# A change to a kernel

A Trainium2 kernel in Tile for eight cores. Each change is traced through the code before it is run; then its result is given, and at the end why.

## The reference

~~~python
import numpy as np
import jax
import jax.numpy as jnp
def _softmax(x, axis=-1):
    return jax.nn.softmax(x, axis=axis)
def _gelu(x):
    return jax.nn.gelu(x, approximate=True)
def _silu(x):
    return jax.nn.silu(x)
def _sigmoid(x):
    return jax.nn.sigmoid(x)
def _layernorm(x, axis=-1, eps=1e-5):
    m = jnp.mean(x, axis=axis, keepdims=True)
    v = jnp.var(x, axis=axis, keepdims=True)
    return (x - m) / jnp.sqrt(v + eps)
def _scatter_add(tgt, idx, src, axis=0):
    return tgt.at[idx].add(src)
def _segment_sum(src, seg, n):
    return jax.ops.segment_sum(src, seg, n)
kernel_name = 'mk_adj_preln_d1_adj_512_4799a3'
def setup_float32(seed: int = 0):
    np.random.seed(seed)
    _w = jnp.asarray
    def _rec_inputs():
        import jax
        import jax.numpy as jnp
        _gk = jax.random.key(0)
        x = -0.0002928 + 1 * jax.random.normal(jax.random.fold_in(_gk, 1), (8192, 512), jnp.float32)
        _a = jax.random.bernoulli(jax.random.fold_in(_gk, 2), 0.000488281, (8192, 8192))
        _a = jnp.logical_or(_a, jnp.swapaxes(_a, -1, -2))
        _a = jnp.logical_or(_a, jnp.eye(8192, dtype=bool))
        _af = _a.astype(jnp.float32)
        _af = _af * jax.random.uniform(jax.random.fold_in(_gk, 3), (8192, 8192), jnp.float32, 0.05, 5.41998)
        adj = _af
        return x, adj
    x, adj = _rec_inputs()
    def _L0_gnn_setup():
        import jax, jax.numpy as jnp
        import numpy as np
        N = 8192
        D = 512
        EPS = 1e-12
        key = jax.random.key(0)
        k1, k2 = jax.random.split(key)
        cur = jax.random.normal(k1, (N, D), dtype=jnp.float32)
        incidence_m = jax.random.normal(k2, (N, N), dtype=jnp.float32)
        return {'cur': cur, 'incidence_m': incidence_m}
    _L0_gnn_all = _L0_gnn_setup()
    _L0_gnn_in = {k: v for k, v in _L0_gnn_all.items() if k in ()}
    del _L0_gnn_all
    return {
        "x": x,
        "adj": adj,
    }
def reference_float32(x, adj):
    import jax
    import jax.numpy as jnp
    def _L0_gnn_ref(cur, incidence_m):
        import jax, jax.numpy as jnp
        import numpy as np
        N = 8192
        D = 512
        EPS = 1e-12
        mask = incidence_m > 0
        head = jax.lax.stop_gradient(mask.astype(incidence_m.dtype))
        head = head / jnp.maximum(jnp.sqrt(jnp.sum(head * head, axis=-1, keepdims=True)), EPS)
        inc = incidence_m + head
        edge_fea = inc @ cur
        edge_degree = jnp.sum(inc, axis=-1, keepdims=True)
        return edge_fea / edge_degree
    h = jnp.maximum(_layernorm(x, axis=-1), 0.0)
    x = x + _L0_gnn_ref(h, adj)
    return x
_drawn_inputs = setup_float32
def setup_float32(seed=0):
    import zlib
    import numpy as np
    out = dict(_drawn_inputs(seed))
    spreads = {}
    factors = {}
    for name, (base, spread) in spreads.items():
        noise = np.random.default_rng([zlib.crc32(name.encode()), seed]).standard_normal(out[name].shape)
        drawn = base * np.exp(spread * noise) if base else spread * noise
        out[name] = jnp.asarray(drawn.astype(out[name].dtype))
    for name, factor in factors.items():
        out[name] = (out[name] * factor).astype(out[name].dtype)
    return out
def setup_inputs():
    return {k: jnp.asarray(v).astype(jnp.bfloat16) for k, v in setup_float32(0).items()}
def reference(**inputs):
    out = reference_float32(**{k: v.astype(jnp.float32) for k, v in inputs.items()})
    return jax.tree.map(lambda v: v.astype(jnp.bfloat16), out)
~~~

## The kernel

This version passes the check below.

~~~python
import itertools
import concourse.bass as bass
from concourse import mybir
AF = mybir.ActivationFunctionType
ALU = mybir.AluOpType
BF = mybir.dt.bfloat16
F16 = mybir.dt.float16
F32 = mybir.dt.float32
U32 = mybir.dt.uint32
ET = mybir.EngineType
GROUPS = [list(range(8))]
NB = 8
NX = 6
def input_shard_spec():
    return {
        "x": (("core_a", "core_b", "hbm"), None),
        "adj": (("core_a", "core_b", "hbm"), None),
    }
def kernel(tc, ins, outs):
    nc = tc.nc
    x, adj, out = ins["x"], ins["adj"], outs[0]
    adj_v = adj[:, :].rearrange("(i c t) (r q f) -> t q c i r f", i=4, c=32, t=8, r=8, q=4)
    out_v = out[:, :].rearrange("(r p t) d -> t p r d", r=8, p=128, t=8)
    x_v = x[:, :].rearrange("(p t) d -> p t d", p=128, t=8)
    with (
        tc.sbuf_pool(name="one", bufs=1) as one,
        tc.sbuf_pool(name="work", bufs=2) as wk,
        tc.psum_pool(name="ps", bufs=4) as pp,
    ):
        nc.scalar.preload_act_table_set("sqrt_and_others")
        xs = one.tile([128, 8, 512], BF, name="xs")
        A, S, SQ, RP, DEG, AT, PS = {}, {}, {}, {}, {}, {}, {}
        tiny = one.tile([128, 1], F32, name="tiny")
        nc.vector.memset(tiny[:], -1.1754944e-38)
        epsc = one.tile([128, 1], F32, name="epsc")
        nc.vector.memset(epsc[:], 1e-5)
        half = one.tile([128, 1], F32, name="half")
        nc.vector.memset(half[:], 4096.0)
        mark = one.tile([128, 1], F32, name="mark")
        Bq = one.tile([128, 128], BF, name="Bq")
        nc.gpsimd.memset(Bq[:], 1.0)
        for q in range(4):
            v = Bq[32 * q:32 * q + 32, :].rearrange("p (b i) -> p b i", b=4)
            nc.gpsimd.affine_select(out=v, in_=v, compare_op=ALU.is_equal, fill=0.0, base=0,
                                    pattern=[[0, 4], [-1, 32]], channel_multiplier=1)
        sel = one.tile([128, 2, 4], F32, name="sel")
        nc.vector.memset(sel[:], 0.0)
        for q in range(4):
            nc.vector.memset(sel[32 * q:32 * q + 32, :, q:q + 1], 1.0)
        Ht = [one.tile([128, 8, 512], BF, name=f"H{t}") for t in range(8)]
        def load(b, eng):
            if b not in A:
                A[b] = wk.tile([128, 4, 8, 256], BF, name="a", bufs=3)
            for i in range(4):
                for q in range(4):
                    eng.dma_start(out=A[b][32 * q:32 * q + 32, i], in_=adj_v[b, q, :, i])
        def flat(b, i):
            return A[b][:, i].rearrange("p r f -> p (r f)")
        def junk():
            return wk.tile([128, 2048], BF, name="junk", bufs=1)
        def sign(b, i, cnt):
            nc.scalar.activation(junk()[:], flat(b, i), AF.Sign, bias=tiny[:], accum_out=cnt[:, i:i + 1])
        def dve_count(b, i, cnt):
            j = wk.tile([128, 2048], BF, name="hd", bufs=3)
            nc.vector.tensor_scalar(out=j[:], in0=flat(b, i), scalar1=0.0, scalar2=0.0, op0=ALU.is_gt, op1=ALU.add,
                                    accum_out=cnt[:, i:i + 1])
            nc.vector.tensor_scalar(out=cnt[:, i:i + 1], in0=cnt[:, i:i + 1], scalar1=2.0, scalar2=-2048.0,
                                    op0=ALU.mult, op1=ALU.add)
        def count_mm(b, ch, i0=0, i1=4):
            pc = pp.tile([128, 4], F32, name="pc", bufs=2)
            nc.tensor.matmul(pc[:, i0:i1], Bq[:], ch[:, i0:i1], start=True, stop=True)
            if i0 == 0:
                SQ[b] = wk.tile([128, 4], F32, name="sq", bufs=3)
            nc.scalar.activation(SQ[b][:, i0:i1], pc[:, i0:i1], AF.Sqrt, bias=half[:], scale=0.5)
        def recip_s(b, i0=0, i1=4):
            if i0 == 0:
                S[b] = wk.tile([128, 4], F32, name="s", bufs=3)
            nc.vector.tensor_scalar(out=S[b][:, i0:i1], in0=SQ[b][:, i0:i1], scalar1=1e-12, scalar2=None, op0=ALU.max)
            nc.vector.reciprocal(S[b][:, i0:i1], S[b][:, i0:i1])
        def asum(b, i):
            if i == 0:
                RP[b] = wk.tile([128, 4], F32, name="rp", bufs=3)
            nc.scalar.activation(junk()[:], flat(b, i), AF.Copy, accum_out=RP[b][:, i:i + 1])
        HD = {}
        def part(b, i0, i1, m):
            return A[b][:, i0:i1].rearrange("p i r (c m e) -> p (i r) m c e", m=4, e=2)[:, :, m]
        def p_head(b, m, i0=0, i1=4):
            if (b, m) not in HD:
                HD[b, m] = wk.tile([128, 4, 8, 64], BF, name="hd", bufs=3)
            for i in range(i0, i1):
                nc.vector.tensor_scalar(out=HD[b, m][:, i].rearrange("p r (c e) -> p r c e", e=2), in0=part(b, i, i + 1, m), scalar1=0.0,
                                        scalar2=S[b][:, i:i + 1], op0=ALU.is_gt, op1=ALU.mult)
        def p_add(b, m, i0=0, i1=4):
            hd = HD[b, m][:, i0:i1].rearrange("p i r (c e) -> p (i r) c e", e=2)
            nc.vector.tensor_tensor(out=hd, in0=part(b, i0, i1, m), in1=hd, op=ALU.add)
        def p_tr(b, m, i0=0, i1=4):
            if (b, m) not in AT:
                AT[b, m] = wk.tile([128, 8, 128], U32, name="AT", bufs=9)
            nc.vector.transpose(out=AT[b, m][:].rearrange("p r (i c) -> p i r c", i=4)[:, i0:i1],
                                in_=HD[b, m][:, i0:i1].bitcast(U32))
        def mm(b, m, e, r, d0=0, d1=512):
            if b == 0:
                ps = PS.setdefault((0, 0), None) or pp.tile([128, 512], F32, name="ps", bufs=4)
                PS[0, 0] = ps
                ps = ps[:, d0:d1]
            else:
                if (b, d0) not in PS:
                    PS[b, d0] = pp.tile([128, 512], F32, name="ps", bufs=4)
                ps = PS[b, d0][:, :d1 - d0]
            w = AT[b, m][:, r, :].bitcast(BF).rearrange("p (i e) -> p i e", e=2)
            nc.tensor.matmul(ps, w[:, :, e], Ht[2 * m + e][:, r, d0:d1],
                             start=(m + e + r == 0 and (b > 0 or d0 == 0)), stop=(m == 3 and e == 1 and r == 7))
        def deg_prep(b):
            hl2 = wk.tile([128, 2, 4], BF, name="hl2")
            nc.vector.tensor_copy(out=hl2[:, 0, :], in_=RP[b][:])
            nc.vector.tensor_tensor(out=hl2[:, 1, :], in0=RP[b][:], in1=hl2[:, 0, :], op=ALU.subtract)
            return hl2
        def deg_mm(b, hl2):
            pd = pp.tile([128, 8], F32, name="pd", bufs=2)
            nc.tensor.matmul(pd[:], Bq[:], hl2[:].rearrange("p a b -> p (a b)"), start=True, stop=True)
            return pd[:].rearrange("p (a b) -> p a b", a=2)
        def deg_fin(b, pd):
            dj = wk.tile([128, 2, 4], F32, name="dj")
            d1 = wk.tile([128, 1], F32, name="d1")
            deg = wk.tile([128, 1], F32, name="deg")
            nc.vector.tensor_tensor_reduce(out=dj[:, 0, :], in0=SQ[b][:], in1=sel[:, 0, :],
                                           scale=1.0, scalar=0.0, op0=ALU.mult, op1=ALU.add, accum_out=d1[:])
            nc.vector.tensor_tensor_reduce(out=dj[:], in0=pd, in1=sel[:],
                                           scale=1.0, scalar=d1[:], op0=ALU.mult, op1=ALU.add, accum_out=deg[:])
            nc.vector.reciprocal(deg[:], deg[:])
            DEG[b] = deg
        def finish_mul(b, d0, d1):
            n = d1 - d0
            o = wk.tile([128, n], BF, name=f"o{n}")
            nc.vector.scalar_tensor_tensor(out=o[:], in0=PS[b, d0][:, :n], scalar=DEG[b][:], in1=xs[:, b, d0:d1],
                                           op0=ALU.mult, op1=ALU.add)
            return o
        def fin(b):
            o = finish_mul(b, 0, 512)
            recv = wk.tile([128, 8, 512], BF, name="recv")
            with tc.collective(replica_groups=GROUPS, sems=1, shared_outs=[recv[:]]) as cc:
                inc = cc.remote_dma_broadcast_einops(recv[:], o[:], remote_sem=cc.sems[0],
                                                     repeat="R p f -> S p R f")
                cc.wait_inc(cc.sems[0], inc, acquire=[recv[:]])
            (nc.sync if b >= 6 else nc.gpsimd).dma_start(out=out_v[b], in_=recv[:])
        with tc.manual_schedule(engines={ET.PE, ET.DVE, ET.Activation, ET.SP}):
            for m in range(0, NX, 2):
                nc.sync.dma_start(out=xs[:, m:m + 2, :], in_=x_v[:, m:m + 2, :])
            load(0, nc.sync)
            load(1, nc.sync)
            st = one.tile([128, 8, 6], F32, name="st")
            mv = one.tile([128, 8, 2], F32, name="mv")
            rstd = one.tile([128, 8], F32, name="rstd")
            nmr = one.tile([128, 8], F32, name="nmr")
            A[2] = wk.tile([128, 4, 8, 256], BF, name="a", bufs=3)
            a2 = A[2][:].rearrange("p i r f -> p (i r f)")
            hx = wk.tile([128, 6, 512], BF, name="recv")
            hl = ([hx[:, 0, :]] + [a2[:, 4096 * t + 1792:4096 * t + 2304] for t in range(2)]
                  + [hx[:, t, :] for t in range(1, 6)])
            ev, seq = [], itertools.count()
            def at(t, f, *args):
                ev.append((t, next(seq), f, args))
            def run(until=1e9):
                todo = sorted((v for v in ev if v[0] < until), key=lambda v: v[:2])
                ev[:] = [v for v in ev if v[0] >= until]
                for _, _, f, args in todo:
                    f(*args)
            CNT, HL2 = {}, {}
            def warm(n):
                PS[1, 0] = pp.tile([128, 512], F32, name="ps", bufs=4)
                for _ in range(n):
                    nc.tensor.matmul(PS[1, 0][:], Bq[:], xs[:, 0, :], start=True, stop=True)
            def do_sign(b, i, on_dve=False):
                if i == 0:
                    CNT[b] = wk.tile([128, 4], F16, name="cnt", bufs=3)
                with nc.allow_low_precision(reason="a count up to 2048 is exact in fp16"):
                    (dve_count if on_dve else sign)(b, i, CNT[b])
            def do_cmm(b, i0=0, i1=4):
                count_mm(b, CNT.pop(b), i0, i1)
            def do_deg_prep(b):
                HL2[b] = deg_prep(b)
            def do_deg(b):
                deg_fin(b, deg_mm(b, HL2.pop(b)))
            def piece(t, b, m):
                at(t, p_head, b, m)
                at(t + 2.2, p_add, b, m)
                at(t + 4.6, p_tr, b, m)
            def piece_now(t, b, m):
                at(t, p_head, b, m)
                at(t + 0.001, p_add, b, m)
                at(t + 0.002, p_tr, b, m)
            def ln_stats(lo, hi):
                for t in range(lo, hi):
                    nc.vector.bn_stats(out=st[:, t, :], in_=xs[:, t, :])
                for t in range(lo, hi):
                    nc.vector.bn_aggr(out=mv[:, t, :], in_=st[:, t, :])
            def ln_sqrt(lo, hi):
                nc.scalar.activation(rstd[:, lo:hi], mv[:, lo:hi, 1], AF.Sqrt, bias=epsc[:])
            def ln_recip(lo, hi):
                r = rstd[:, lo:hi]
                nc.vector.reciprocal(r, r)
                nc.vector.scalar_tensor_tensor(out=nmr[:, lo:hi], in0=mv[:, lo:hi, 0], scalar=-1.0, in1=r,
                                               op0=ALU.mult, op1=ALU.mult)
            def load_rest():
                nc.vector.memset(xs[:, NX:, 0:1], 0.0)
                nc.sync.dma_start(out=xs[:, NX:, :], in_=x_v[:, NX:, :])
            ln_stats(0, NX)
            do_sign(0, 0)
            ln_sqrt(0, NX)
            do_sign(0, 1, True)
            ln_recip(0, NX)
            for t in range(2):
                nc.vector.tensor_scalar(out=hl[t], in0=xs[:, t, :], scalar1=mv[:, t, 0:1],
                                        scalar2=rstd[:, t:t + 1], op0=ALU.subtract, op1=ALU.mult)
            for k, (m, b) in enumerate(((1, 1), (2, 0), (2, 1), (3, 0), (3, 1))):
                piece_now(35 + 3.6 * k, b, m)
            def mms(t, b, m, e):
                for r in range(8):
                    at(t + 0.263 * r, mm, b, m, e, r)
            for m in range(4):
                for b in range(2):
                    for e in range(2):
                        if m + b == 0:
                            for d0 in (0, 256):
                                for r in range(8):
                                    at(29 + 2.1 * e + d0 / 256 + 0.1 * r, mm, b, m, e, r, d0, d0 + 256)
                        else:
                            bb, ee = (b, e) if m < 3 else (e, b)
                            mms(29.8 + 8.4 * m + 4.2 * b + 2.1 * e, bb, m, ee)
            with tc.collective(replica_groups=GROUPS, sems=10, shared_outs=[h[:] for h in Ht]) as cc:
                used = []
                def bcast(t, d0, d1):
                    sem = cc.sems[len(used)]
                    used.append(sem)
                    dst = Ht[t][:, :, d0:d1]
                    inc = cc.remote_dma_broadcast_einops(dst, hl[t][:, d0:d1], remote_sem=sem,
                                                         repeat="R p f -> S p R f")
                    cc.wait_inc(sem, inc, acquire=[dst])
                def send(t):
                    if t < 2:
                        nc.vector.tensor_scalar(out=hl[t], in0=hl[t], scalar1=0.0, scalar2=None, op0=ALU.max)
                        bcast(t, 0, 256)
                        bcast(t, 256, 512)
                    else:
                        nc.scalar.activation(hl[t], xs[:, t, :], AF.Relu, bias=nmr[:, t:t + 1],
                                             scale=rstd[:, t:t + 1])
                        bcast(t, 0, 512)
                at(19, do_sign, 0, 2)
                at(20.5, do_sign, 0, 3, True)
                at(21.4, do_cmm, 0)
                at(21.7, warm, 18)
                at(22.2, recip_s, 0)
                for i in range(3):
                    at((21.9, 24, 26)[i], do_sign, 1, i)
                at(22.3, p_head, 0, 0)
                at(23.4, p_add, 0, 0)
                at(24.5, send, 0)
                at(24.6, send, 1)
                at(25, p_tr, 0, 0)
                at(26.6, do_sign, 1, 3, True)
                at(27.8, p_head, 0, 1)
                at(27.9, do_cmm, 1)
                at(28.7, recip_s, 1)
                at(29.1, p_head, 1, 0)
                at(29.4, p_add, 1, 0)
                at(29.5, p_tr, 1, 0)
                at(29.6, p_add, 0, 1)
                at(29.7, p_tr, 0, 1)
                for t in range(2, 6):
                    at(29.2, send, t)
                for i in range(4):
                    at(34 + 2 * i, asum, 0, i)
                at(25.05, load_rest)
                at(38.5, ln_stats, NX, 8)
                at(40.9, asum, 1, 0)
                at(41, ln_sqrt, NX, 8)
                at(41.1, ln_recip, NX, 8)
                at(45, send, 6)
                for i in range(1, 3):
                    at(43.2 + 2 * i, asum, 1, i)
                at(47.4, do_sign, 2, 0)
                at(49, send, 7)
                at(36.5, load, 2, nc.sync)
                run(49.05)
            at(50, do_sign, 2, 1)
            at(51.5, asum, 1, 3)
            at(53, do_sign, 2, 2)
            at(54, do_sign, 2, 3, True)
            for i in range(4):
                at(58.2 + 2 * i, do_sign, 3, i)
            at(50, load, 3, nc.sync)
            at(57.9, do_cmm, 2)
            at(57.95, recip_s, 2)
            for b in range(2):
                at(51 + b, do_deg_prep, b)
                at(60 + 0.2 * b, do_deg, b)
            LAST = ((0, 256), (256, 384), (384, 448), (448, 512))
            def T(b):
                return 62.9 + 16.8 * (b - 2)
            for b in range(2, NB):
                for m in range(4):
                    (piece_now if b == 2 and m == 0 else piece)({2: 58 + 3.6 * m, 3: T(b) - 9.5 + 4 * m}.get(b, T(b) - 12 + 4.2 * m), b, m)
                    for e in range(2):
                        if b < NB - 1:
                            mms(T(b) + 4.2 * m + 2.1 * e, b, m, e)
                        else:
                            for d0, d1 in LAST:
                                for r in range(8):
                                    at(T(b) + 16.8 * d0 / 512 + (d1 - d0) / 512 * (4.2 * m + 2.1 * e + 0.26 * r),
                                       mm, b, m, e, r, d0, d1)
                for i in range(4):
                    at((T(b) + (4 if b == 2 else 0.8) if b < NB - 1 else T(b) - 8) + 2 * i, asum, b, i)
                    if b >= 4:
                        at(T(b) - 26 + 2 * i, do_sign, b, i)
                if b >= 3:
                    z = 0.4 if b == 3 else 0
                    at(T(b) - 13.6 + z, do_cmm, b)
                    at(T(b) - 12.4 + z, recip_s, b)
                if b >= 4:
                    at(T(b) - 45, load, b, nc.sync)
                at(T(b) + (15.8 if b < NB - 2 else 12 if b < NB - 1 else 2), do_deg_prep, b)
                at(T(b) + (19.5 if b < NB - 2 else 14.5 if b < NB - 1 else 5.5), do_deg, b)
            for b in range(NB - 1):
                at(T(b + 1) + (3 if b < NB - 2 else 0.3) if b > 1 else 64.3 + 4 * b, fin, b)
            run(T(NB - 1) + 0.5)
            tail = wk.tile([128, 4, 8, 256], BF, name="a", bufs=3)
            tail = tail[:].rearrange("p i r f -> p (i r f)")
            recvs = [tail[:, 8 * d0:8 * d1].rearrange("p (r f) -> p r f", r=8) for d0, d1 in LAST]
            with tc.collective(replica_groups=GROUPS, sems=len(LAST), shared_outs=recvs) as cc:
                def write(eng, k):
                    d0, d1 = LAST[k]
                    eng.dma_start(out=out_v[NB - 1][:, :, d0:d1], in_=recvs[k])
                def fin_last(k):
                    d0, d1 = LAST[k]
                    o = finish_mul(NB - 1, d0, d1)
                    inc = cc.remote_dma_broadcast_einops(recvs[k], o[:], remote_sem=cc.sems[k],
                                                         repeat="R p f -> S p R f")
                    cc.wait_inc(cc.sems[k], inc, acquire=[recvs[k]])
                    if k == len(LAST) - 1:
                        nc.scalar.copy(mark[:], o[:, 0:1])
                        write(nc.scalar, k - 1)
                    if k != len(LAST) - 2:
                        write(nc.sync, k)
                for k, (d0, d1) in enumerate(LAST):
                    at(T(NB - 1) + 16.8 * d1 / 512 + 0.2, fin_last, k)
                run()
~~~

## The check

Each version is built for the chip and then run in the instruction-level simulator with its race detector on. The run must end, and the outputs must be finite and agree with the reference within bounds. A version can fail by a data race, a semaphore race, a deadlock, NaN or inf, wrong values, a read of memory that it has not written, or a refusal by the build. The simulator fills memory that was never written with NaN and refuses most reads of bytes that still belong to an earlier tile. Tile gives a tile its slot at its first write; tiles of one tag take their slots in the order in which the code first writes them, while other ready work may be reordered; a deadlock over slots is found when the kernel is built.

## Change 1, to the kernel above

~~~diff
--- before.py
+++ after.py
@@ -293,13 +293,13 @@
             at(57.95, recip_s, 2)
             for b in range(2):
                 at(51 + b, do_deg_prep, b)
-                at(60 + 0.2 * b, do_deg, b)
+                at(68.7 + 9.4 * b, do_deg, b)
             LAST = ((0, 256), (256, 384), (384, 448), (448, 512))
             def T(b):
                 return 62.9 + 16.8 * (b - 2)
             for b in range(2, NB):
                 for m in range(4):
-                    (piece_now if b == 2 and m == 0 else piece)({2: 58 + 3.6 * m, 3: T(b) - 9.5 + 4 * m}.get(b, T(b) - 12 + 4.2 * m), b, m)
+                    (piece_now if b == 2 else piece)({2: 58 + 3.6 * m, 3: T(b) - 9.5 + 4 * m}.get(b, T(b) - 12 + 4.2 * m), b, m)
                     for e in range(2):
                         if b < NB - 1:
                             mms(T(b) + 4.2 * m + 2.1 * e, b, m, e)
@@ -321,7 +321,7 @@
                 at(T(b) + (15.8 if b < NB - 2 else 12 if b < NB - 1 else 2), do_deg_prep, b)
                 at(T(b) + (19.5 if b < NB - 2 else 14.5 if b < NB - 1 else 5.5), do_deg, b)
             for b in range(NB - 1):
-                at(T(b + 1) + (3 if b < NB - 2 else 0.3) if b > 1 else 64.3 + 4 * b, fin, b)
+                at(T(b + 1) + (3 if b < NB - 2 else 0.3) if b > 1 else 68.75 + 9.4 * b, fin, b)
             run(T(NB - 1) + 0.5)
             tail = wk.tile([128, 4, 8, 256], BF, name="a", bufs=3)
             tail = tail[:].rearrange("p i r f -> p (i r f)")
~~~

### Trace

1. The hunks.
   - Hunk 1a: `do_deg` for blocks 0 and 1 moves from 60 and 60.2 to 68.7 and 78.1. It touches tags `pd`, `dj`, `d1`, `deg`, and reads `SQ[b]`, `HL2[b]`, `sel`.
   - Hunk 1b: all four pieces of block 2 use `piece_now`, so `p_add` and `p_tr` follow `p_head` by 0.001 and 0.002. It touches tags `hd` and `AT`.
   - Hunk 2: `fin` for blocks 0 and 1 moves from 64.3 and 68.3 to 68.75 and 78.15. It touches `PS[0,0]`, `PS[1,0]`, `DEG`, `o512`, `recv`.

2. Order within the moved pairs. `deg_fin` sets `DEG[b] = deg` at 68.7 and 78.1. `finish_mul` reads `DEG[b]` at 68.75 and 78.15. Each producer precedes its reader, so no missing name arises.

3. Tag `hl2`, two slots by the pool default. `do_deg_prep` takes them at 51 (b=0) and 52 (b=1); the third is b=2 at T(2)+15.8 = 78.7. The reader `deg_mm(0)` comes at 68.7 and `deg_mm(1)` at 78.1, both before 78.7. This closes.

4. Tag `deg`, two slots: first writes at 68.7, 78.1, and b=2 at T(2)+19.5 = 82.4. The third needs `deg` of block 0, last read by `fin(0)` at 68.75. This closes. `dj` and `d1` are read only within `deg_fin`.

5. Tag `ps`, four slots. `PS[0,0]`, `PS[1,0]`, `PS[2,0]` (T(2) = 62.9), `PS[3,0]` (T(3) = 79.7), then `PS[4,0]` at T(4) = 96.5. The fifth needs `fin(0)` at 68.75, and the sixth (113.3) needs `fin(1)` at 78.15. This closes.

6. Tag `sq`, three slots: `SQ[b] = wk.tile([128, 4], F32, name="sq", bufs=3)`. Its first write is the Sqrt activation in `count_mm`. The writes run as follows:
   - b=0 at 21.4, b=1 at 27.9, b=2 at 57.9.
   - b=3 at `T(b) - 13.6 + z` = 79.7 − 13.6 + 0.4 = 66.5.
   
   The fourth `sq` tile must reuse the slot of `SQ[0]`. Does `SQ[0]` still have a reader to come? `deg_fin` reads it: `in0=SQ[b][:], in1=sel[:, 0, :]`. With the change that read stands at 68.7, after 66.5. Before the change it stood at 60.

7. Does a cycle close? `recip_s` for b=3 stands at T(3) − 12.4 + 0.4 = 67.7 and reads `SQ[3]` on VectorE. All these events sit in one list, sorted by time in `run(T(NB - 1) + 0.5)`, under `manual_schedule` with DVE and Activation among the engines, so each keeps the code's order.
   - Activation at 66.5 needs a slot, so it needs the release of `SQ[0]`, which depends on all its accessors, `deg_fin(0)` among them.
   - VectorE reaches `deg_fin(0)` (68.7) only after `recip_s(3)` (67.7).
   - `recip_s(3)` needs the Sqrt result from Activation at 66.5.
   
   The other slots do not help: `SQ[1]` is read by `deg_fin(1)` at 78.1 and `SQ[2]` by `deg_fin(2)` at 82.4. All three slots are held at 66.5. The Trainium skill's PSUM page treats that engine's queue as strict FIFO, so the chip could not pull `deg_fin(0)` forward either. The cycle is closed.

8. Could a different time for b=3 loosen this? The z term of 0.4 is included, and 66.5 < 67.7 < 68.7 leaves no tie. `SQ[0]` is not rebound, and `tensor_tensor_reduce` names it directly, so the late read is real.

9. Hunk 1b, tag `hd`, three slots. The pieces of b=2 now start at 58, 61.6, 65.2 and 68.8, each with head, add and transpose adjacent, so each `hd` tile is finished before the next is needed. The counter tile of `dve_count` at 54 is also finished at once. Slots free earlier than before.

10. Hunk 1b, tag `AT`, nine slots. Blocks 0 and 1 fill eight; `AT[2,0]` at 58.002 is the ninth. `AT[2,1]` at 61.602 needs `AT[0,0]`, whose matmuls lie at 29 to 32. `AT[2,2]` (65.202) and `AT[2,3]` (68.802) need the next-oldest tiles, `AT[1,0]` and `AT[0,1]`, used by matmuls before 45. The matmuls of b=2 start at 62.9, after `AT[2,0]`, and m=1 at 67.1 follows 61.602. This closes.

11. Tag `rp`, three slots: `RP[3]` is first written at T(3)+0.8 = 80.5, and `RP[0]` is last read by `deg_prep` at 51. This closes, so `sq` is the only tag broken.

12. Weighing: the one fault is the wait between the fourth `sq` tile and the delayed `deg_fin(0)`. It holds on every schedule, because both engines are kept in code order, and slot allocation meets it when the kernel is built. The forecast is a deadlock over slots.

Verdict before the run: it deadlocks (chance of passing: 3 in 100).

### Result

The version deadlocked.

~~~text
concourse.bass_interp.DeadlockException: Deadlock detected!
Tile a_653 (needed by I-654, InstDMACopy from kernel.py::56) is waiting for a slot of tag 'a' (without tag= or offset=, a tile's tag is its name) of pool 'work' (bufs=3); all of that tag's slots are held by a_175, a_483, a_511.
Tile sq_638 (needed by I-639, InstActivation from kernel.py::74) is waiting for a slot of tag 'sq' (without tag= or offset=, a tile's tag is its name) of pool 'work' (bufs=3); all of that tag's slots are held by sq_210, sq_271, sq_563.
If the tiles on a line above must be live at the same time, raise bufs= for their tag or give some of them another tag.
Core 0, ins I-644, InstActivation from kernel.py::83 deadlocked waiting for instruction I-639, InstActivation from kernel.py::74 to start in instruction I-644
Core 0, ins I-649, InstTensorScalarPtr from kernel.py::78 deadlocked waiting for instruction I-639, InstActivation from kernel.py::74 to complete in instruction I-649
Core 0, ins I-650, InstReciprocal from kernel.py::79 deadlocked waiting for instruction I-649, InstTensorScalarPtr from kernel.py::78 to complete in instruction I-650
Core 0, ins I-655, InstDMACopy from kernel.py::56 deadlocked waiting for instruction I-654, InstDMACopy from kernel.py::56 to start in instruction I-655
Core 0, ins I-656, InstDMACopy from kernel.py::56 deadlocked waiting for instruction I-655, InstDMACopy from kernel.py::56 to start in instruction I-656
Core 0, ins I-661, InstDMACopy from kernel.py::56 deadlocked waiting for instruction I-660, InstDMACopy from concourse/ker
~~~

## Trying a fix

Steps 6 and 7 found this. The waiting `sq_638` (I-639, line 74) is `SQ[3]`, held out by `sq_210`, `sq_271` and `sq_563`, blocks 0 to 2. I-649 and I-650 are `recip_s(3)`, ahead of `deg_fin(0)`. A fourth `sq` slot keeps the delayed reads.

~~~diff
--- before.py
+++ after.py
@@ -71,5 +71,5 @@
             nc.tensor.matmul(pc[:, i0:i1], Bq[:], ch[:, i0:i1], start=True, stop=True)
             if i0 == 0:
-                SQ[b] = wk.tile([128, 4], F32, name="sq", bufs=3)
+                SQ[b] = wk.tile([128, 4], F32, name="sq", bufs=4)
             nc.scalar.activation(SQ[b][:, i0:i1], pc[:, i0:i1], AF.Sqrt, bias=half[:], scale=0.5)
         def recip_s(b, i0=0, i1=4):
~~~

With four slots, `SQ[3]` is written at 66.5 without a release. `SQ[4]` at 82.9 follows `deg_fin(0)` at 68.7, and `SQ[5]` at 99.7 follows `deg_fin(1)` at 78.1. The `a` wait is downstream: the load at 68.3 needs `A[2]`, whose last `asum` is at 72.9 on Activation. Tiles total roughly 193 KiB of 208, and the slot adds a few bytes. A hidden fault around the moved `fin` collectives is the remaining risk, and a small one. Chance of passing: 93 in 100.

The patched version passed the check.

The run confirms that a fourth `sq` slot is enough; the patched version was not run on a chip. It does not measure the space total. The patch cures the fault, with no added order and no part of the change lost, for one more small slot in SBUF. By the code, `recip_s(3)` could instead stand between `deg_fin(0)` at 68.7 and its reader `p_head(3, 0)` at 70.2, but Activation would then wait for `deg_fin(0)`; no run tried that.

## Why change 1 failed

The deciding rule is Tile's: a slot is kept until its last reader is done, since a tile's release depends on all its accessors. A wait for a slot closes a cycle when that reader stands, on an engine kept in code order, behind work that needs the new tile, and no other slot of the tag can come free. In the passing kernel `do_deg` for block 0 at 60 let `SQ[0]` go before the fourth `sq` write at 66.5.

On a chip. The build stops while the instructions are being ordered, so no program exists and nothing reaches a chip.

The trace in hindsight. The forecast was right, and steps 6 and 7 decided it.

Step 10 says the matmuls of `AT[0,0]` "lie at 29 to 32"; the last is at 29 + 2.1 + 1 + 0.7 = 32.8, still far before 61.602.

Step 11, "`sq` is the only tag broken", omits tag `a`, which the message also prints as full. That wait is a consequence, since `asum(2, 0)` sits behind the blocked Sqrt, and the patched version passed with `bufs=3` left on `a`.

Step 5 lists `PS[0,0]` first, but `warm` writes `PS[1,0]` at 21.7. The fifth tile still needs `fin(0)` at 68.75 and the sixth `fin(1)` at 78.15; the closing stands.

To carry over. When a change delays the last reader of a rotating tile on an engine kept in code order, count that tag's first writes up to the new time, and check whether the delayed reader, or anything ahead of it on its engine, depends on the write that needs the freed slot or on work held behind that write.
